# Moving the batch-0 mean spreading and centring off the Vector engine, folding the root buffer into q, and rescheduling the batch-1 hand-over

A Trainium2 kernel in raw Bass, reviewed for correctness before it was run.

## The reference

~~~python
import numpy as np
import jax
import jax.numpy as jnp
def _softmax(x, axis=-1):
    return jax.nn.softmax(x, axis=axis)
def _gelu(x):
    return jax.nn.gelu(x, approximate=True)
def _silu(x):
    return jax.nn.silu(x)
def _sigmoid(x):
    return jax.nn.sigmoid(x)
def _layernorm(x, axis=-1, eps=1e-05):
    m = jnp.mean(x, axis=axis, keepdims=True)
    v = jnp.var(x, axis=axis, keepdims=True)
    return (x - m) / jnp.sqrt(v + eps)
def _scatter_add(tgt, idx, src, axis=0):
    return tgt.at[idx].add(src)
def _segment_sum(src, seg, n):
    return jax.ops.segment_sum(src, seg, n)
kernel_name = 'mk_conv_preact_d1_conv_nhwc384_r2_3da043'
def setup_inputs(seed: int=0):
    np.random.seed(seed)
    _w = jnp.asarray
    def _rec_inputs():
        import jax
        import jax.numpy as jnp
        _gk = jax.random.key(seed)
        x = 0.0001064 + 1 * jax.random.normal(jax.random.fold_in(_gk, 1), (2, 128, 128, 192), jnp.float32)
        return x
    x = _rec_inputs()
    def _L0_conv_setup():
        import jax, jax.numpy as jnp
        import numpy as np
        WINDOW = (1, 5, 20)
        FILL = 1.0
        def box_sum(x, axis, w):
            if w == 1:
                return x
            lo = w // 2
            hi = w - lo - 1
            xm = jnp.moveaxis(x, axis, -1)
            shp = xm.shape
            xr = xm.reshape(-1, 1, shp[-1])
            k = jnp.ones((1, 1, w), x.dtype)
            y = jax.lax.conv_general_dilated(xr, k, window_strides=(1,), padding=[(lo, hi)])
            return jnp.moveaxis(y.reshape(shp), -1, axis)
        key = jax.random.key(seed)
        x = jax.random.normal(key, (2, 128, 128, 192), dtype=jnp.float32)
        return {'x': x}
    _L0_conv_all = _L0_conv_setup()
    _L0_conv_in = {k: v for k, v in _L0_conv_all.items() if k in ()}
    del _L0_conv_all
    return {'x': x}
def reference(x):
    import jax
    import jax.numpy as jnp
    def _L0_conv_ref(x):
        import jax, jax.numpy as jnp
        import numpy as np
        WINDOW = (1, 5, 20)
        FILL = 1.0
        def box_sum(x, axis, w):
            if w == 1:
                return x
            lo = w // 2
            hi = w - lo - 1
            xm = jnp.moveaxis(x, axis, -1)
            shp = xm.shape
            xr = xm.reshape(-1, 1, shp[-1])
            k = jnp.ones((1, 1, w), x.dtype)
            y = jax.lax.conv_general_dilated(xr, k, window_strides=(1,), padding=[(lo, hi)])
            return jnp.moveaxis(y.reshape(shp), -1, axis)
        w0, w1, w2 = WINDOW
        s = box_sum(box_sum(x, 1, w0), 2, w1)
        num = box_sum(s * s, 3, w2)
        d = box_sum(box_sum(box_sum(x * x, 1, w0), 2, w1), 3, w2)
        c0 = box_sum(jnp.ones((x.shape[1],), x.dtype), 0, w0)
        c1 = box_sum(jnp.ones((x.shape[2],), x.dtype), 0, w1)
        norm = c0[:, None] * c1[None, :]
        denum = d * norm[None, :, :, None]
        return jnp.nan_to_num(num / denum, nan=FILL)
    def _gn(v, G=32, eps=1e-05):
        B_, H_, W_, C_ = v.shape
        g = v.reshape(B_, H_, W_, G, C_ // G)
        m = jnp.mean(g, axis=(1, 2, 4), keepdims=True)
        s = jnp.var(g, axis=(1, 2, 4), keepdims=True)
        return ((g - m) / jnp.sqrt(s + eps)).reshape(v.shape)
    def _ln_c(v, eps=1e-06):
        m = jnp.mean(v, axis=-1, keepdims=True)
        s = jnp.var(v, axis=-1, keepdims=True)
        return (v - m) / jnp.sqrt(s + eps)
    def _ln_t(v, eps=1e-05):
        m = jnp.mean(v, axis=-1, keepdims=True)
        s = jnp.var(v, axis=-1, keepdims=True)
        return (v - m) / jnp.sqrt(s + eps)
    def _to_tokens(v):
        B_, H_, W_, C_ = v.shape
        return v.reshape(B_, H_ * W_, C_)
    def _from_tokens(t, like):
        return t.reshape(like.shape)
    x = x + _L0_conv_ref(_gn(x))
    return x
_drawn_inputs = setup_inputs
def setup_inputs(seed=0):
    import zlib
    import numpy as np
    out = dict(_drawn_inputs(seed))
    spreads = {}
    factors = {}
    for name, (base, spread) in spreads.items():
        noise = np.random.default_rng([zlib.crc32(name.encode()), seed]).standard_normal(out[name].shape)
        drawn = base * np.exp(spread * noise) if base else spread * noise
        out[name] = jnp.asarray(drawn.astype(out[name].dtype))
    for name, factor in factors.items():
        out[name] = (out[name] * factor).astype(out[name].dtype)
    return out
~~~

## The kernel before

This version passed the check below.

~~~python
from contextlib import ExitStack
import concourse.bass as bass
from concourse import mybir
F32 = mybir.dt.float32
ALU = mybir.AluOpType
ACT = mybir.ActivationFunctionType
AX = mybir.AxisListType
BATCH, ROWS, W, C = 2, 128, 128, 192
GROUPS = 32
GC = C // GROUPS
W_WIN, C_WIN = 5, 20
W_LO = W_WIN // 2
C_LO = C_WIN // 2
C_HI = C_WIN - C_LO - 1
EPS = 1e-5
TINY = 1e-26
CA = 128
CB = C - CA
NA = CA + C_LO
B0 = CA - C_HI - 1
NB = C - B0
PAIR = 2
STEP = 8
PPS = STEP // PAIR
STEPS = ROWS // STEP
TOTAL = BATCH * STEPS
PAIRS = STEPS * PPS
PCOLS = PAIR * C
TILES = PCOLS // 128
QUAD = 2
RING = 4
LEAD = 3
RAW = 10
SLOTS = RAW + STEPS
HOME = (RAW, 0)
LOADS = 8
LOAD_STEPS = STEPS // LOADS
BLOCK = 32
BLOCKS = ROWS // BLOCK
SPB = BLOCK // STEP
LATE_SETS = ((0, 3), (1, 2))
TRIPLES = (2 * BLOCKS, 2 * len(LATE_SETS))
COUNT = tuple(ROWS * GC // n for n in TRIPLES)
STATS_FROM = 7
STATS_STEPS = 4
MEAN_AT, VAR_AT = (STEPS - 1, 0), (STEPS - 1, 3)
def static(v):
    return isinstance(v, int)
def wait_count(eng, sem, count):
    if not static(count) or count > 0:
        eng.wait_ge(sem, count)
def window_ratio_kernel(nc, x, out):
    ctx = ExitStack()
    with ctx:
        sb = lambda name, shape: ctx.enter_context(nc.sbuf_tensor(name, shape, F32))
        ps = lambda name: ctx.enter_context(nc.psum_tensor(name, [128, 512], F32))
        sem = lambda name: ctx.enter_context(nc.semaphore(name))
        xs = sb("xs", [128, SLOTS * STEP, C])
        xc = sb("xc", [128, RING, PCOLS])
        xc2 = sb("xc2", [128, RING, PCOLS])
        s2 = [sb(f"s2_{i}", [128, PCOLS]) for i in range(2)]
        u = [sb(f"u_{i}", [128, PCOLS]) for i in range(2)]
        r0 = [sb(f"r0_{i}", [128, PCOLS]) for i in range(2)]
        q = [sb(f"q_{i}", [128, PCOLS]) for i in range(2)]
        t1 = sb("t1", [128, PPS, PCOLS])
        t2 = sb("t2", [128, QUAD, PCOLS])
        b5 = sb("b5", [128, W])
        b5d = sb("b5d", [128, W])
        b20a = sb("b20a", [128, NA])
        b20b = sb("b20b", [128, PAIR, NB])
        b20a_r = [sb(f"b20a_r{b}", [128, NA]) for b in range(BATCH)]
        b20b_r = [sb(f"b20b_r{b}", [128, PAIR, NB]) for b in range(BATCH)]
        mean_c = [sb(f"mean_c{b}", [128, C]) for b in range(BATCH)]
        averager = [sb(f"averager{b}", [128, 128]) for b in range(BATCH)]
        c1_row = sb("c1_row", [128, W])
        c1_mean = sb("c1_mean", [128, PCOLS])
        mean_tiles = sb("mean_tiles", [128, CA + 2 * CB])
        tiny_bias = sb("tiny_bias", [128, 1])
        triples = [sb(f"triples{b}", [128, GROUPS, TRIPLES[b], 3]) for b in range(BATCH)]
        dev = sb("dev", [128, GROUPS, TRIPLES[0]])
        mean_sum = sb("mean_sum", [128, GROUPS])
        dev_sum = sb("dev_sum", [128, GROUPS])
        m2_sum = sb("m2_sum", [128, GROUPS])
        ssq_c = sb("ssq_c", [128, CA + 2 * CB])
        inv_var = sb("inv_var", [128, 2])
        S = [ps("S0"), ps("S1")]
        U = [ps("U0"), ps("U1")]
        D = [ps("D0"), ps("D1")]
        N = [ps("N0"), ps("N1")]
        mean_ps = D[0][:, PCOLS:PCOLS + GROUPS]
        var_ps = D[1][:, PCOLS:PCOLS + 2]
        mean_tiles_ps = D[1][:, PCOLS + 2:PCOLS + 4]
        loaded0 = [sem(f"loaded0_{j}") for j in range(LOADS)]
        loaded1 = [sem(f"loaded1_{j}") for j in range(len(LATE_SETS))]
        raw_kept = sem("raw_kept")
        mean_tiles_ready = sem("mean_tiles_ready")
        mean_tiles_in_psum = sem("mean_tiles_in_psum")
        c1_mean_ready = sem("c1_mean_ready")
        raw_centred = sem("raw_centred")
        consts_ready = sem("consts_ready")
        pool_own = sem("pool_own")
        dve_own = sem("dve_own")
        mean_sum_ready = sem("mean_sum_ready")
        mean_in_psum = sem("mean_in_psum")
        ssq_ready = sem("ssq_ready")
        var_in_psum = sem("var_in_psum")
        mean_ready = sem("mean_ready")
        b20_ready = sem("b20_ready")
        xc_ready = sem("xc_ready")
        xc2_ready = sem("xc2_ready")
        s_ready = sem("s_ready")
        u_ready = sem("u_ready")
        s2_ready = sem("s2_ready")
        us_ready = sem("us_ready")
        d_ready = sem("d_ready")
        n_ready = sem("n_ready")
        r0_ready = sem("r0_ready")
        q_ready = sem("q_ready")
        measured = sem("measured")
        t1_ready = sem("t1_ready")
        t2_ready = sem("t2_ready")
        ratio_ready = sem("ratio_ready")
        out_ready = sem("out_ready")
        stored = [sem("stored0"), sem("stored1")]
        block = ctx.enter_context(nc.Block())
        def x_rows(n, b, pairs=1):
            return xs[:, bass.ds((n - b * PAIRS) * PAIR + HOME[b] * STEP, pairs * PAIR), :]
        def dram_rows(t, b, step, count):
            return t[b, bass.ds((step - b * STEPS) * STEP, count * STEP), :, :].rearrange("h w c -> w h c")
        def raw_box(n, pairs=1):
            flat = xs[:, 0:RAW * STEP, :].rearrange("p r c -> p (r c)")
            return flat[:, bass.ds(n * PCOLS, pairs * PCOLS)]
        def centre(eng, ops, n, k, b):
            wait_count(eng, s_ready, n - RING + 1)
            wait_count(eng, xc2_ready, n - RING + 1)
            for c0, c1 in ((0, CA), (CA, C)):
                to = xc[:, k % RING, PAIR * c0:PAIR * c1].rearrange("p (r c) -> p r c", r=PAIR)
                mean = mean_c[b][:, c0:c1].unsqueeze(1).to_broadcast([128, PAIR, c1 - c0])
                last = ops.tensor_tensor(to, x_rows(n, b)[:, :, c0:c1], mean, ALU.subtract)
            last.then_inc(xc_ready, 1)
        @block.sync
        def _(sp):
            for j in range(LOADS):
                sp.dma_start(x_rows(j * LOAD_STEPS * PPS, 0, LOAD_STEPS * PPS),
                             dram_rows(x, 0, j * LOAD_STEPS, LOAD_STEPS)).then_inc(loaded0[j], 16)
            def store(t, b, parity):
                sp.wait_ge(out_ready, (PPS // QUAD) * (t + 1))
                sp.dma_start(dram_rows(out, b, t, 1), x_rows(PPS * t, b, PPS)).then_inc(stored[parity], 16)
            def load1(t):
                arrived = next(loaded1[j] for j, blocks in enumerate(LATE_SETS) if t // SPB in blocks)
                sp.dma_start(x_rows(PAIRS + PPS * t, 1, PPS), dram_rows(x, 1, STEPS + t, 1)).then_inc(arrived, 16)
            for t in range(STEPS):
                if t < RAW:
                    sp.wait_ge(s2_ready, PPS * (t + 1))
                    load1(t)
                store(t, 0, t % 2)
                if 0 < t <= STEPS - RAW:
                    sp.wait_ge(stored[(t - 1) % 2], 16 * ((t - 1) // 2 + 1))
                    load1(RAW + t - 1)
            with sp.Fori(STEPS // 2, STEPS) as i:
                store(2 * i, 1, 0)
                store(2 * i + 1, 1, 1)
            for parity in range(2):
                sp.wait_ge(stored[parity], 16 * TOTAL // 2)
        def wait_loaded1(eng, j):
            eng.wait_ge(loaded1[j], 16 * SPB * len(LATE_SETS[j]))
        @block.gpsimd
        def _(pool):
            own = [0]
            def band(ap, conditions):
                nc.gpsimd.memset(ap, 1.0).then_inc(pool_own, 1)
                own[0] += 1
                for base, channel, pattern in conditions:
                    pool.wait_ge(pool_own, own[0])
                    nc.gpsimd.affine_select(out=ap, in_=ap, compare_op=ALU.is_ge, fill=0.0, base=base,
                                            pattern=pattern, channel_multiplier=channel)\
                      .then_inc(pool_own, 1)
                    own[0] += 1
            band(b5[:, :], [(W_LO, -1, [[1, W]]), (W_LO, 1, [[-1, W]])])
            band(b20a[:, :], [(C_HI, -1, [[1, NA]]), (C_LO, 1, [[-1, NA]])])
            band(b20b[:, :, :], [
                (B0 - CA + C_HI, -1, [[CB, PAIR], [1, NB]]), (CA - B0 + C_LO, 1, [[-CB, PAIR], [-1, NB]]),
                (0, 1, [[-CB, PAIR], [0, NB]]), (CB - 1, -1, [[CB, PAIR], [0, NB]])])
            pool.wait_ge(pool_own, own[0])
            nc.gpsimd.memset(averager[1][:, :], 1.0 / (TRIPLES[1] * 128))
            nc.gpsimd.memset(averager[0][:, :], 1.0 / (TRIPLES[0] * 128)).then_inc(consts_ready, 1)
            def centre_raw(n):
                box = raw_box(n, QUAD).rearrange("p (n w) -> p n w", n=QUAD)
                nc.gpsimd.tensor_tensor(box, box, c1_mean[:, :].unsqueeze(1).to_broadcast([128, QUAD, PCOLS]),
                                        ALU.subtract).then_inc(raw_centred, 1)
            def step(t, b, raw=False):
                for k in range(0, PPS, QUAD):
                    if raw:
                        centre_raw(PPS * t + k)
                    for m in range(k + QUAD, k + 2 * QUAD):
                        centre(pool, nc.gpsimd, PPS * t + m, m, b)
            for j in range(LOADS):
                pool.wait_ge(loaded0[j], 16)
            pool.wait_ge(raw_kept, PPS * RAW)
            pool.wait_ge(mean_ready, 1)
            pool.wait_ge(c1_mean_ready, 1)
            step(0, 0, True)
            with pool.Fori(1, RAW) as t:
                step(t, 0, True)
            with pool.Fori(RAW, STEPS - 1) as t:
                step(t, 0)
            for n in (PAIRS - 2, PAIRS - 1):
                centre(pool, nc.gpsimd, n, n, 0)
            for j in range(len(LATE_SETS)):
                wait_loaded1(pool, j)
            pool.wait_ge(mean_ready, 2)
            for n in (PAIRS, PAIRS + 1):
                centre(pool, nc.gpsimd, n, n, 1)
            with pool.Fori(STEPS, TOTAL - 1) as t:
                step(t, 1)
            for n in (2 * PAIRS - 2, 2 * PAIRS - 1):
                centre(pool, nc.gpsimd, n, n, 1)
        @block.scalar
        def _(act):
            def square_xc(t, buf):
                act.wait_ge(xc_ready, t + 1)
                wait_count(act, u_ready, PPS * (t - 1))
                nc.scalar.activation(xc2[buf][:, :, :], xc[buf][:, :, :], ACT.Square).then_inc(xc2_ready, 1)
            def first_stage(t, k, raw):
                n = PPS * t + k
                if raw:
                    act.wait_ge(raw_centred, (PPS // QUAD) * t + k // QUAD + 1)
                    source = raw_box(n)
                else:
                    act.wait_ge(s_ready, n + 1)
                    source = S[k % 2][:, 0:PCOLS]
                wait_count(act, n_ready, n - 1)
                nc.scalar.activation(s2[k % 2][:, :], source, ACT.Square).then_inc(s2_ready, 1)
                act.wait_ge(u_ready, n + 1)
                wait_count(act, d_ready, n - 1)
                nc.scalar.activation(u[k % 2][:, :], U[k % 2][:, 0:PCOLS], ACT.Copy).then_inc(us_ready, 1)
            def take_root(n, k):
                act.wait_ge(d_ready, n + 1)
                wait_count(act, q_ready, n - 1)
                nc.scalar.activation(r0[k % 2][:, :], D[k % 2][:, 0:PCOLS], ACT.Abs_reciprocal_sqrt,
                                     bias=tiny_bias[:, 0:1]).then_inc(r0_ready, 1)
            def square_root(n, k):
                act.wait_ge(r0_ready, n + 1)
                wait_count(act, t2_ready, n - 1)
                nc.scalar.activation(q[k % 2][:, :], r0[k % 2][:, :], ACT.Square).then_inc(q_ready, 1)
            def square_xc(n, k):
                act.wait_ge(xc_ready, n + 1)
                wait_count(act, u_ready, n - RING + 1)
                nc.scalar.activation(xc2[:, k % RING, :], xc[:, k % RING, :], ACT.Square).then_inc(xc2_ready, 1)
            def step(t, raw=False, to_raw=False, last=False):
                for k in range(PPS):
                    n = PPS * t + k
                    end = k == PPS - 1
                    if not (last and end):
                        first_stage(t + end, 0 if end else k + 1, to_raw if end else raw)
                    take_root(n, k)
                    if not (last and k + LEAD >= PPS):
                        square_xc(n + LEAD, k + LEAD)
                    square_root(n, k)
            act.wait_ge(consts_ready, 2)
            for n in range(PPS * RAW):
                act.wait_ge(s_ready, n + 1)
                nc.scalar.activation(raw_box(n), S[n % 2][:, 0:PCOLS], ACT.Copy).then_inc(raw_kept, 1)
            for n in range(LEAD):
                square_xc(n, n)
            first_stage(0, 0, True)
            step(0, True, True)
            with act.Fori(1, RAW - 1) as t:
                step(t, True, True)
            step(RAW - 1, True, False)
            with act.Fori(RAW, TOTAL - 1) as t:
                step(t)
            step(TOTAL - 1, last=True)
        @block.tensor
        def _(pe):
            def box5(bank, data, k, weights):
                for j in range(TILES):
                    tile = data[:, k % RING, 128 * j:128 * (j + 1)]
                    mm = nc.tensor.matmul(bank[k % 2][:, 128 * j:128 * (j + 1)], tile, weights[:, :],
                                          start=True, stop=True)
                return mm
            def box5_raw(n):
                for r in range(PAIR):
                    row, half = (HOME[0] * STEP) + PAIR * n + r, slice(CB * r, CB * (r + 1))
                    nc.tensor.matmul(S[n % 2][:, 128 * r:128 * (r + 1)], xs[:, row, 0:CA], b5[:, :],
                                     start=True, stop=True)
                    mm = nc.tensor.matmul(S[n % 2][half, 128 * PAIR:PCOLS], xs[:, row, CA:C], b5[:, :],
                                          start=True, stop=True)
                return mm
            def first_stage(n, k, raw):
                if not raw:
                    pe.wait_ge(xc_ready, n + 1)
                    wait_count(pe, s2_ready, n - 1)
                    box5(S, xc, k, b5).then_inc(s_ready, 1)
                pe.wait_ge(xc2_ready, n + 1)
                wait_count(pe, us_ready, n - 1)
                box5(U, xc2, k, b5d).then_inc(u_ready, 1)
            def box20(bank, data, b):
                o = bank[:, 0:PCOLS].rearrange("p (r c) -> p r c", r=PAIR)
                nc.tensor.matmul(o[:, 0, 0:NA], data[:, 0:128], b20a_r[b][:, :], start=True, stop=False,
                                 skip_group_check=True)
                nc.tensor.matmul(o[:, 1, 0:NA], data[:, 128:256], b20a_r[b][:, :], start=False, stop=False,
                                 skip_group_check=True)
                return nc.tensor.matmul(o[:, :, B0:C], data[:, 256:384], b20b_r[b][:, :, :], start=False, stop=True,
                                        skip_group_check=True)
            def second_stage(n, k, b, extra=None):
                pe.wait_ge(us_ready, n + 1)
                wait_count(pe, t1_ready, n - 1)
                mm = box20(D[k % 2], u[k % 2], b)
                if extra is not None:
                    mm = extra()
                mm.then_inc(d_ready, 1)
                pe.wait_ge(s2_ready, n + 1)
                wait_count(pe, t2_ready, n - 1)
                box20(N[k % 2], s2[k % 2], b).then_inc(n_ready, 1)
            def average_means(b):
                pe.wait_ge(mean_sum_ready, b + 1)
                return nc.tensor.matmul(mean_ps, averager[b][:, :], mean_sum[:, :], start=True, stop=True)
            def average_tiles(to, data):
                for j in range(2):
                    mm = nc.tensor.matmul(to[:, j:j + 1], data[:, 128 * j:128 * (j + 1)], averager[0][:, 0:1],
                                          start=True, stop=True)
                return mm
            def average_squares(b):
                pe.wait_ge(ssq_ready, b + 1)
                return average_tiles(var_ps, ssq_c)
            def step(t, b, raw=False, to_raw=False, last=False, extras=None):
                for k in range(PPS):
                    n = PPS * t + k
                    end = k == PPS - 1
                    if not (last and end):
                        first_stage(n + 1, k + 1, to_raw if end else raw)
                    second_stage(n, k, b, extras.get((t, k)) if extras else None)
            pe.wait_ge(consts_ready, 2)
            for n in range(PPS * RAW):
                if n % (PPS * LOAD_STEPS) == 0:
                    pe.wait_ge(loaded0[n // (PPS * LOAD_STEPS)], 16)
                wait_count(pe, raw_kept, n - 1)
                box5_raw(n).then_inc(s_ready, 1)
            average_means(0).then_inc(mean_in_psum, 1)
            pe.wait_ge(mean_tiles_ready, 1)
            average_tiles(mean_tiles_ps, mean_tiles).then_inc(mean_tiles_in_psum, 1)
            average_squares(0).then_inc(var_in_psum, 1)
            first_stage(0, 0, True)
            pe.wait_ge(b20_ready, 1)
            step(0, 0, True, True)
            with pe.Fori(1, RAW - 1) as t:
                step(t, 0, True, True)
            pe.wait_ge(raw_kept, PPS * RAW)
            step(RAW - 1, 0, True, False)
            with pe.Fori(RAW, MEAN_AT[0]) as t:
                step(t, 0)
            for t in range(MEAN_AT[0], STEPS):
                step(t, 0, extras={MEAN_AT: lambda: average_means(1), VAR_AT: lambda: average_squares(1)})
            pe.wait_ge(b20_ready, 2)
            with pe.Fori(STEPS, TOTAL - 1) as t:
                step(t, 1)
            step(TOTAL - 1, 1, last=True)
        @block.vector
        def _(dve):
            own = [0]
            def link(ins):
                own[0] += 1
                ins.then_inc(dve_own, 1)
                dve.wait_ge(dve_own, own[0])
            def measure(b, j, g0, count):
                for g in range(count):
                    home = HOME[b] * STEP
                    rows = xs[:, home:home + ROWS, bass.ds((g0 + g) * GC, GC)]\
                        .rearrange("p (a r) c -> p a r c", r=BLOCK)
                    if b:
                        first, second = LATE_SETS[j]
                        rows = rows[:, first:second + 1:second - first, :, :]
                    else:
                        rows = rows[:, j, :, :]
                    to = triples[b][:, bass.ds(g0 + g, 1), 2 * j:2 * j + 2, :]
                    last = nc.vector.bn_stats(to.rearrange("p g a b -> p (g a b)"), rows)
                return last
            def sum_means(b):
                nc.vector.tensor_reduce(mean_sum[:, :], triples[b][:, :, :, 1], AX.X, ALU.add)\
                  .then_inc(mean_sum_ready, 1)
            def spread_mean(b):
                mean_g = mean_ps.unsqueeze(2)
                nc.vector.tensor_copy(mean_c[b][:, :].rearrange("p (g c) -> p g c", g=GROUPS),
                                      mean_g.to_broadcast([128, GROUPS, GC])).then_inc(mean_ready, 1)
                link(nc.vector.tensor_tensor(dev[:, :, 0:TRIPLES[b]], triples[b][:, :, :, 1],
                                             mean_g.to_broadcast([128, GROUPS, TRIPLES[b]]), ALU.subtract))
            def sum_squares(b):
                d = dev[:, :, 0:TRIPLES[b]]
                link(nc.vector.tensor_tensor(d, d, d, ALU.mult))
                link(nc.vector.tensor_reduce(dev_sum[:, :], d, AX.X, ALU.add))
                link(nc.vector.tensor_reduce(m2_sum[:, :], triples[b][:, :, :, 2], AX.X, ALU.add))
                link(nc.vector.scalar_tensor_tensor(m2_sum[:, :], dev_sum[:, :], float(COUNT[b]), m2_sum[:, :],
                                                    ALU.mult, ALU.add))
                link(nc.vector.tensor_copy(ssq_c[:, 0:C].rearrange("p (g c) -> p g c", g=GROUPS),
                                           m2_sum[:, :].unsqueeze(2).to_broadcast([128, GROUPS, GC])))
                nc.vector.tensor_copy(ssq_c[:, C:C + CB], ssq_c[:, CA:C]).then_inc(ssq_ready, 1)
            def fold_variance(b):
                link(nc.vector.tensor_scalar(inv_var[:, :], var_ps, 1.0 / COUNT[0], EPS, ALU.mult, ALU.add))
                link(nc.vector.reciprocal(inv_var[:, :], inv_var[:, :]))
                nc.vector.tensor_scalar(b20a_r[b][:, :], b20a[:, :], inv_var[:, 0:1], None, ALU.mult)
                nc.vector.tensor_scalar(b20b_r[b][:, :, :], b20b[:, :, :], inv_var[:, 1:2], None, ALU.mult)\
                  .then_inc(b20_ready, 1)
            def quotient(n, k):
                dve.wait_ge(q_ready, n + 1)
                nc.vector.scalar_tensor_tensor(t1[:, k, :], D[k % 2][:, 0:PCOLS], -TINY, q[k % 2][:, :],
                                               ALU.add, ALU.mult).then_inc(t1_ready, 1)
                dve.wait_ge(n_ready, n + 1)
                nc.vector.scalar_tensor_tensor(t2[:, k % QUAD, :], N[k % 2][:, 0:PCOLS], TINY, q[k % 2][:, :],
                                               ALU.add, ALU.mult).then_inc(t2_ready, 1)
            def finish(t, n, k, b):
                flat = lambda a: a.rearrange("p a b -> p (a b)")
                ratio = flat(t1[:, k - QUAD + 1:k + 1, :])
                rows = flat(x_rows(n - QUAD + 1, b, QUAD))
                dve.wait_ge(t2_ready, n + 1)
                nc.vector.scalar_tensor_tensor(ratio, ratio, 2.0, flat(t2[:, :, :]), ALU.add, ALU.mult)\
                  .then_inc(ratio_ready, 1)
                dve.wait_ge(ratio_ready, (PPS // QUAD) * t + k // QUAD + 1)
                nc.vector.scalar_tensor_tensor(rows, ratio, 1.0, rows, ALU.min, ALU.add).then_inc(out_ready, 1)
            def step(t, b, before=None, after=None):
                for k in range(PPS):
                    n = PPS * t + k
                    if before and (t, k) in before:
                        before[t, k]()
                    quotient(n, k)
                    if after:
                        after(k)
                    if k % QUAD == QUAD - 1:
                        finish(t, n, k, b)
            def sum_and_spread_tiles():
                dve.wait_ge(mean_sum_ready, 1)
                link(nc.vector.tensor_copy(mean_tiles[:, 0:C].rearrange("p (g c) -> p g c", g=GROUPS),
                                           mean_sum[:, :].unsqueeze(2).to_broadcast([128, GROUPS, GC])))
                nc.vector.tensor_copy(mean_tiles[:, C:C + CB], mean_tiles[:, CA:C]).then_inc(mean_tiles_ready, 1)
            def spread_c1_mean():
                dve.wait_ge(mean_tiles_in_psum, 1)
                for j in range(TILES):
                    col = mean_tiles_ps[:, j // 2:j // 2 + 1]
                    last = nc.vector.tensor_scalar(c1_mean[:, 128 * j:128 * (j + 1)], c1_row[:, :], col, None,
                                                   ALU.mult)
                last.then_inc(c1_mean_ready, 1)
            nc.vector.memset(tiny_bias[:, :], -TINY)
            link(nc.vector.memset(c1_row[:, :], float(W_WIN)))
            for e in range(W_LO):
                for w in (e, W - 1 - e):
                    last = nc.vector.memset(c1_row[:, w:w + 1], float(W_LO + 1 + e))
            link(last)
            dve.wait_ge(consts_ready, 1)
            nc.vector.scalar_tensor_tensor(b5d[:, :], b5[:, :], -1.0, c1_row[:, :], ALU.mult, ALU.mult)\
              .then_inc(consts_ready, 1)
            for j in range(BLOCKS):
                for load in range(j * LOADS // BLOCKS, (j + 1) * LOADS // BLOCKS):
                    dve.wait_ge(loaded0[load], 16)
                last = measure(0, j, 0, GROUPS)
            link(last)
            sum_means(0)
            sum_and_spread_tiles()
            dve.wait_ge(mean_in_psum, 1)
            spread_mean(0)
            dve.wait_ge(mean_ready, 1)
            for n in range(QUAD):
                centre(dve, nc.vector, n, n, 0)
            spread_c1_mean()
            sum_squares(0)
            dve.wait_ge(var_in_psum, 1)
            fold_variance(0)
            with dve.Fori(0, STATS_FROM) as t:
                step(t, 0)
            share = GROUPS // (STATS_STEPS * PPS)
            for j in range(len(LATE_SETS)):
                wait_loaded1(dve, j)
                with dve.Fori(0, STATS_STEPS) as s:
                    step(STATS_FROM + STATS_STEPS * j + s, 0,
                         after=lambda k: measure(1, j, share * (PPS * s + k), share).then_inc(measured, 1))
            dve.wait_ge(measured, len(LATE_SETS) * STATS_STEPS * PPS)
            sum_means(1)
            def take_mean():
                dve.wait_ge(q_ready, PPS * MEAN_AT[0] + MEAN_AT[1] + 1)
                spread_mean(1)
            def take_variance():
                dve.wait_ge(q_ready, PPS * VAR_AT[0] + VAR_AT[1] + 1)
                fold_variance(1)
            for t in range(STATS_FROM + len(LATE_SETS) * STATS_STEPS, STEPS):
                step(t, 0, before={MEAN_AT: take_mean, (MEAN_AT[0], MEAN_AT[1] + 1): lambda: sum_squares(1),
                                   VAR_AT: take_variance})
            with dve.Fori(STEPS, TOTAL) as t:
                step(t, 1)
def kernel(x):
    import numpy as np
    import concourse.bacc as bacc
    from concourse.bass_utils import run_bass_kernel_spmd
    nc = bacc.Bacc("TRN2", target_bir_lowering=False, num_devices=1)
    x = np.ascontiguousarray(x)
    x_dram = nc.dram_tensor("x", x.shape, F32, kind="ExternalInput").ap()
    out_dram = nc.dram_tensor("out", x.shape, F32, kind="ExternalOutput").ap()
    window_ratio_kernel(nc, x_dram, out_dram)
    r = run_bass_kernel_spmd(nc, [{"x": x}], core_ids=[0])
    return r.results[0]["out"]
~~~

## The change

The change shortens the serial prologue and the hand-over between the two batches. The mean-times-window-count table becomes rank-one matmuls into the spare bank `N[1]`, copied out by the Scalar engine, and GpSimd centres the first pairs. The reciprocal root is squared in place in `q`, and the sums of squares go straight into `ssq_c`. At the last step of batch 0 the mean moves one pair later, the Vector engine takes statistics as soon as the matmul signals them, and the Scalar engine's look-ahead squares are redistributed. The sync queue issues late loads before the next store.

~~~diff
--- before.py
+++ after.py
@@ -42,9 +42,9 @@
 TRIPLES = (2 * BLOCKS, 2 * len(LATE_SETS))
 COUNT = tuple(ROWS * GC // n for n in TRIPLES)
 STATS_FROM = 7
 STATS_STEPS = 4
-MEAN_AT, VAR_AT = (STEPS - 1, 0), (STEPS - 1, 3)
+MEAN_AT, VAR_AT = (STEPS - 1, 1), (STEPS - 1, 3)
 def static(v):
     return isinstance(v, int)
 def wait_count(eng, sem, count):
     if not static(count) or count > 0:
@@ -59,9 +59,8 @@
         xc = sb("xc", [128, RING, PCOLS])
         xc2 = sb("xc2", [128, RING, PCOLS])
         s2 = [sb(f"s2_{i}", [128, PCOLS]) for i in range(2)]
         u = [sb(f"u_{i}", [128, PCOLS]) for i in range(2)]
-        r0 = [sb(f"r0_{i}", [128, PCOLS]) for i in range(2)]
         q = [sb(f"q_{i}", [128, PCOLS]) for i in range(2)]
         t1 = sb("t1", [128, PPS, PCOLS])
         t2 = sb("t2", [128, QUAD, PCOLS])
         b5 = sb("b5", [128, W])
@@ -73,29 +72,27 @@
         mean_c = [sb(f"mean_c{b}", [128, C]) for b in range(BATCH)]
         averager = [sb(f"averager{b}", [128, 128]) for b in range(BATCH)]
         c1_row = sb("c1_row", [128, W])
         c1_mean = sb("c1_mean", [128, PCOLS])
-        mean_tiles = sb("mean_tiles", [128, CA + 2 * CB])
         tiny_bias = sb("tiny_bias", [128, 1])
         triples = [sb(f"triples{b}", [128, GROUPS, TRIPLES[b], 3]) for b in range(BATCH)]
         dev = sb("dev", [128, GROUPS, TRIPLES[0]])
         mean_sum = sb("mean_sum", [128, GROUPS])
         dev_sum = sb("dev_sum", [128, GROUPS])
         m2_sum = sb("m2_sum", [128, GROUPS])
-        ssq_c = sb("ssq_c", [128, CA + 2 * CB])
+        ssq_c = sb("ssq_c", [128, C])
         inv_var = sb("inv_var", [128, 2])
         S = [ps("S0"), ps("S1")]
         U = [ps("U0"), ps("U1")]
         D = [ps("D0"), ps("D1")]
         N = [ps("N0"), ps("N1")]
-        mean_ps = D[0][:, PCOLS:PCOLS + GROUPS]
-        var_ps = D[1][:, PCOLS:PCOLS + 2]
-        mean_tiles_ps = D[1][:, PCOLS + 2:PCOLS + 4]
+        mean_ps = D[1][:, PCOLS:PCOLS + GROUPS]
+        var_ps = D[1][:, PCOLS + GROUPS:PCOLS + GROUPS + 2]
+        c1_mean_ps = N[1][:, 0:PCOLS]
         loaded0 = [sem(f"loaded0_{j}") for j in range(LOADS)]
         loaded1 = [sem(f"loaded1_{j}") for j in range(len(LATE_SETS))]
         raw_kept = sem("raw_kept")
-        mean_tiles_ready = sem("mean_tiles_ready")
-        mean_tiles_in_psum = sem("mean_tiles_in_psum")
+        c1_mean_in_psum = sem("c1_mean_in_psum")
         c1_mean_ready = sem("c1_mean_ready")
         raw_centred = sem("raw_centred")
         consts_ready = sem("consts_ready")
         pool_own = sem("pool_own")
@@ -152,12 +149,12 @@
             for t in range(STEPS):
                 if t < RAW:
                     sp.wait_ge(s2_ready, PPS * (t + 1))
                     load1(t)
-                store(t, 0, t % 2)
                 if 0 < t <= STEPS - RAW:
                     sp.wait_ge(stored[(t - 1) % 2], 16 * ((t - 1) // 2 + 1))
                     load1(RAW + t - 1)
+                store(t, 0, t % 2)
             with sp.Fori(STEPS // 2, STEPS) as i:
                 store(2 * i, 1, 0)
                 store(2 * i + 1, 1, 1)
             for parity in range(2):
@@ -197,8 +194,10 @@
             for j in range(LOADS):
                 pool.wait_ge(loaded0[j], 16)
             pool.wait_ge(raw_kept, PPS * RAW)
             pool.wait_ge(mean_ready, 1)
+            for n in range(QUAD):
+                centre(pool, nc.gpsimd, n, n, 0)
             pool.wait_ge(c1_mean_ready, 1)
             step(0, 0, True)
             with pool.Fori(1, RAW) as t:
                 step(t, 0, True)
@@ -235,43 +234,48 @@
                 wait_count(act, d_ready, n - 1)
                 nc.scalar.activation(u[k % 2][:, :], U[k % 2][:, 0:PCOLS], ACT.Copy).then_inc(us_ready, 1)
             def take_root(n, k):
                 act.wait_ge(d_ready, n + 1)
-                wait_count(act, q_ready, n - 1)
-                nc.scalar.activation(r0[k % 2][:, :], D[k % 2][:, 0:PCOLS], ACT.Abs_reciprocal_sqrt,
+                wait_count(act, t2_ready, n - 1)
+                nc.scalar.activation(q[k % 2][:, :], D[k % 2][:, 0:PCOLS], ACT.Abs_reciprocal_sqrt,
                                      bias=tiny_bias[:, 0:1]).then_inc(r0_ready, 1)
             def square_root(n, k):
                 act.wait_ge(r0_ready, n + 1)
-                wait_count(act, t2_ready, n - 1)
-                nc.scalar.activation(q[k % 2][:, :], r0[k % 2][:, :], ACT.Square).then_inc(q_ready, 1)
+                nc.scalar.activation(q[k % 2][:, :], q[k % 2][:, :], ACT.Square).then_inc(q_ready, 1)
             def square_xc(n, k):
                 act.wait_ge(xc_ready, n + 1)
                 wait_count(act, u_ready, n - RING + 1)
                 nc.scalar.activation(xc2[:, k % RING, :], xc[:, k % RING, :], ACT.Square).then_inc(xc2_ready, 1)
-            def step(t, raw=False, to_raw=False, last=False):
+            def step(t, raw=False, to_raw=False, last=False, ahead=None):
                 for k in range(PPS):
                     n = PPS * t + k
                     end = k == PPS - 1
                     if not (last and end):
                         first_stage(t + end, 0 if end else k + 1, to_raw if end else raw)
                     take_root(n, k)
-                    if not (last and k + LEAD >= PPS):
-                        square_xc(n + LEAD, k + LEAD)
+                    for m in ahead[k] if ahead else (k + LEAD,):
+                        square_xc(PPS * t + m, m)
                     square_root(n, k)
             act.wait_ge(consts_ready, 2)
+            nc.scalar.activation(q[0][:, 0:1], tiny_bias[:, 0:1], ACT.Abs_reciprocal_sqrt)
             for n in range(PPS * RAW):
                 act.wait_ge(s_ready, n + 1)
                 nc.scalar.activation(raw_box(n), S[n % 2][:, 0:PCOLS], ACT.Copy).then_inc(raw_kept, 1)
+            act.wait_ge(c1_mean_in_psum, 1)
+            nc.scalar.activation(c1_mean[:, :], c1_mean_ps, ACT.Copy).then_inc(c1_mean_ready, 1)
             for n in range(LEAD):
                 square_xc(n, n)
             first_stage(0, 0, True)
             step(0, True, True)
             with act.Fori(1, RAW - 1) as t:
                 step(t, True, True)
             step(RAW - 1, True, False)
-            with act.Fori(RAW, TOTAL - 1) as t:
+            with act.Fori(RAW, STEPS - 1) as t:
                 step(t)
-            step(TOTAL - 1, last=True)
+            step(STEPS - 1, ahead=((3,), (), (4,), (5, 6)))
+            with act.Fori(STEPS, TOTAL - 1) as t:
+                step(t)
+            step(TOTAL - 1, last=True, ahead=((3,), (), (), ()))
         @block.tensor
         def _(pe):
             def box5(bank, data, k, weights):
                 for j in range(TILES):
@@ -315,16 +319,24 @@
                 box20(N[k % 2], s2[k % 2], b).then_inc(n_ready, 1)
             def average_means(b):
                 pe.wait_ge(mean_sum_ready, b + 1)
                 return nc.tensor.matmul(mean_ps, averager[b][:, :], mean_sum[:, :], start=True, stop=True)
-            def average_tiles(to, data):
-                for j in range(2):
-                    mm = nc.tensor.matmul(to[:, j:j + 1], data[:, 128 * j:128 * (j + 1)], averager[0][:, 0:1],
+            def average_squares(b):
+                pe.wait_ge(ssq_ready, b + 1)
+                column = averager[0][:, 0:1]
+                nc.tensor.matmul(var_ps[:, 0:1], ssq_c[:, 0:CA], column, start=True, stop=True)
+                for r in range(PAIR):
+                    mm = nc.tensor.matmul(var_ps[CB * r:CB * (r + 1), 1:2], ssq_c[:, CA:C], column,
                                           start=True, stop=True)
                 return mm
-            def average_squares(b):
-                pe.wait_ge(ssq_ready, b + 1)
-                return average_tiles(var_ps, ssq_c)
+            def spread_c1_mean():
+                for r in range(PAIR):
+                    cols, half = slice(128 * r, 128 * (r + 1)), slice(CB * r, CB * (r + 1))
+                    nc.tensor.matmul(c1_mean_ps[:, cols], mean_c[0][0:1, 0:CA], c1_row[0:1, :],
+                                     start=True, stop=True)
+                    mm = nc.tensor.matmul(c1_mean_ps[half, 128 * PAIR:PCOLS], mean_c[0][0:1, CA:C], c1_row[0:1, :],
+                                          start=True, stop=True)
+                return mm
             def step(t, b, raw=False, to_raw=False, last=False, extras=None):
                 for k in range(PPS):
                     n = PPS * t + k
                     end = k == PPS - 1
@@ -337,12 +349,13 @@
                     pe.wait_ge(loaded0[n // (PPS * LOAD_STEPS)], 16)
                 wait_count(pe, raw_kept, n - 1)
                 box5_raw(n).then_inc(s_ready, 1)
             average_means(0).then_inc(mean_in_psum, 1)
-            pe.wait_ge(mean_tiles_ready, 1)
-            average_tiles(mean_tiles_ps, mean_tiles).then_inc(mean_tiles_in_psum, 1)
+            pe.wait_ge(mean_ready, 1)
+            spread_c1_mean().then_inc(c1_mean_in_psum, 1)
             average_squares(0).then_inc(var_in_psum, 1)
             first_stage(0, 0, True)
+            pe.wait_ge(c1_mean_ready, 1)
             pe.wait_ge(b20_ready, 1)
             step(0, 0, True, True)
             with pe.Fori(1, RAW - 1) as t:
                 step(t, 0, True, True)
@@ -375,27 +388,26 @@
                         rows = rows[:, j, :, :]
                     to = triples[b][:, bass.ds(g0 + g, 1), 2 * j:2 * j + 2, :]
                     last = nc.vector.bn_stats(to.rearrange("p g a b -> p (g a b)"), rows)
                 return last
-            def sum_means(b):
+            def sum_triples(b):
                 nc.vector.tensor_reduce(mean_sum[:, :], triples[b][:, :, :, 1], AX.X, ALU.add)\
                   .then_inc(mean_sum_ready, 1)
+                nc.vector.tensor_reduce(m2_sum[:, :], triples[b][:, :, :, 2], AX.X, ALU.add)
             def spread_mean(b):
                 mean_g = mean_ps.unsqueeze(2)
                 nc.vector.tensor_copy(mean_c[b][:, :].rearrange("p (g c) -> p g c", g=GROUPS),
                                       mean_g.to_broadcast([128, GROUPS, GC])).then_inc(mean_ready, 1)
                 link(nc.vector.tensor_tensor(dev[:, :, 0:TRIPLES[b]], triples[b][:, :, :, 1],
                                              mean_g.to_broadcast([128, GROUPS, TRIPLES[b]]), ALU.subtract))
             def sum_squares(b):
                 d = dev[:, :, 0:TRIPLES[b]]
+                by_channel = lambda a: a[:, :].unsqueeze(2).to_broadcast([128, GROUPS, GC])
                 link(nc.vector.tensor_tensor(d, d, d, ALU.mult))
                 link(nc.vector.tensor_reduce(dev_sum[:, :], d, AX.X, ALU.add))
-                link(nc.vector.tensor_reduce(m2_sum[:, :], triples[b][:, :, :, 2], AX.X, ALU.add))
-                link(nc.vector.scalar_tensor_tensor(m2_sum[:, :], dev_sum[:, :], float(COUNT[b]), m2_sum[:, :],
-                                                    ALU.mult, ALU.add))
-                link(nc.vector.tensor_copy(ssq_c[:, 0:C].rearrange("p (g c) -> p g c", g=GROUPS),
-                                           m2_sum[:, :].unsqueeze(2).to_broadcast([128, GROUPS, GC])))
-                nc.vector.tensor_copy(ssq_c[:, C:C + CB], ssq_c[:, CA:C]).then_inc(ssq_ready, 1)
+                nc.vector.scalar_tensor_tensor(ssq_c[:, :].rearrange("p (g c) -> p g c", g=GROUPS),
+                                               by_channel(dev_sum), float(COUNT[b]), by_channel(m2_sum),
+                                               ALU.mult, ALU.add).then_inc(ssq_ready, 1)
             def fold_variance(b):
                 link(nc.vector.tensor_scalar(inv_var[:, :], var_ps, 1.0 / COUNT[0], EPS, ALU.mult, ALU.add))
                 link(nc.vector.reciprocal(inv_var[:, :], inv_var[:, :]))
                 nc.vector.tensor_scalar(b20a_r[b][:, :], b20a[:, :], inv_var[:, 0:1], None, ALU.mult)
@@ -426,20 +438,8 @@
                     if after:
                         after(k)
                     if k % QUAD == QUAD - 1:
                         finish(t, n, k, b)
-            def sum_and_spread_tiles():
-                dve.wait_ge(mean_sum_ready, 1)
-                link(nc.vector.tensor_copy(mean_tiles[:, 0:C].rearrange("p (g c) -> p g c", g=GROUPS),
-                                           mean_sum[:, :].unsqueeze(2).to_broadcast([128, GROUPS, GC])))
-                nc.vector.tensor_copy(mean_tiles[:, C:C + CB], mean_tiles[:, CA:C]).then_inc(mean_tiles_ready, 1)
-            def spread_c1_mean():
-                dve.wait_ge(mean_tiles_in_psum, 1)
-                for j in range(TILES):
-                    col = mean_tiles_ps[:, j // 2:j // 2 + 1]
-                    last = nc.vector.tensor_scalar(c1_mean[:, 128 * j:128 * (j + 1)], c1_row[:, :], col, None,
-                                                   ALU.mult)
-                last.then_inc(c1_mean_ready, 1)
             nc.vector.memset(tiny_bias[:, :], -TINY)
             link(nc.vector.memset(c1_row[:, :], float(W_WIN)))
             for e in range(W_LO):
                 for w in (e, W - 1 - e):
@@ -452,16 +452,11 @@
                 for load in range(j * LOADS // BLOCKS, (j + 1) * LOADS // BLOCKS):
                     dve.wait_ge(loaded0[load], 16)
                 last = measure(0, j, 0, GROUPS)
             link(last)
-            sum_means(0)
-            sum_and_spread_tiles()
+            sum_triples(0)
             dve.wait_ge(mean_in_psum, 1)
             spread_mean(0)
-            dve.wait_ge(mean_ready, 1)
-            for n in range(QUAD):
-                centre(dve, nc.vector, n, n, 0)
-            spread_c1_mean()
             sum_squares(0)
             dve.wait_ge(var_in_psum, 1)
             fold_variance(0)
             with dve.Fori(0, STATS_FROM) as t:
@@ -472,14 +467,14 @@
                 with dve.Fori(0, STATS_STEPS) as s:
                     step(STATS_FROM + STATS_STEPS * j + s, 0,
                          after=lambda k: measure(1, j, share * (PPS * s + k), share).then_inc(measured, 1))
             dve.wait_ge(measured, len(LATE_SETS) * STATS_STEPS * PPS)
-            sum_means(1)
+            sum_triples(1)
             def take_mean():
-                dve.wait_ge(q_ready, PPS * MEAN_AT[0] + MEAN_AT[1] + 1)
+                dve.wait_ge(d_ready, PPS * MEAN_AT[0] + MEAN_AT[1] + 1)
                 spread_mean(1)
             def take_variance():
-                dve.wait_ge(q_ready, PPS * VAR_AT[0] + VAR_AT[1] + 1)
+                dve.wait_ge(d_ready, PPS * VAR_AT[0] + VAR_AT[1] + 1)
                 fold_variance(1)
             for t in range(STATS_FROM + len(LATE_SETS) * STATS_STEPS, STEPS):
                 step(t, 0, before={MEAN_AT: take_mean, (MEAN_AT[0], MEAN_AT[1] + 1): lambda: sum_squares(1),
                                    VAR_AT: take_variance})
~~~

## The check

The check is the build for the chip, then a run in the instruction-level simulator with its race detector on. The run must end, and the outputs must be finite and agree with the reference within bounds. The ways it can end:

A. it passes
B. a data race: two accesses to the same memory (SBUF, PSUM or DRAM) that nothing orders, a PSUM bank conflict among them
C. a semaphore race: a wait that different increments can meet, or an increment or clear that is not ordered with a wait and can change what the wait sees
D. deadlock or hang: instructions wait on each other for ever, whether the build finds the cycle, the simulator stops, or the run times out
E. NaN or inf turns up in an output or on the way
F. wrong values: finite, but they differ from the reference by more than the check allows
G. a read of memory that was never written or still holds another tile's data, or an access out of bounds
H. the build refuses the kernel: no space, an operand or instruction that the hardware rules do not allow, or a check of the builder such as low-precision accumulation
I. the chip stops the program with an error

## The review, before the run

**Least trusted: reads of bank `D[1]` in step 15.** `mean_ps` and `var_ps` now both lie in `D[1]`, at columns 384:416 and 416:418. The box sums for pairs 61 and 63 occupy columns 0:384 of the same bank.

For pair 61, PE signals `d_ready` = 62. Scalar's `take_root(61, 1)` waits on exactly that and reads `D[1][:, 0:PCOLS]`. `take_mean` now waits on the same value: `dve.wait_ge(d_ready, PPS * MEAN_AT[0] + MEAN_AT[1] + 1)`. It then reads `mean_ps` twice, in the `tensor_copy` and in the `dev` subtraction.

The old wait was on `q_ready`, which Scalar raises only after its read of D. Nothing now orders the two engines on that bank. `take_variance` has the same shape at `d_ready` = 64, against `take_root(63)`.

The columns are disjoint and both sides read. The Trainium skill's page "PSUM — Partial Sum Buffer" nevertheless counts a Scalar read beside a Vector read in one bank and quadrant as a collision, even at disjoint columns.

Overlap is likely. After `q_ready` = 61, Vector runs two 384-column PSUM operations, roughly 1 µs, and reaches `take_mean`. Scalar runs two operations of `first_stage(62)`, roughly 0.9 µs, and starts `take_root(61)`. At 63 both may be released by the same increment. Elsewhere D is read by Vector only after `q_ready`, or in the prologue before `b20_ready` is raised, which PE awaits before step 0, so these two places are the only unordered ones.

**Other places, worked through:**
- `q` in place: `take_root(n)` waits for `t2_ready` ≥ n-1, so both Vector reads of pair n-2 are done. `square_root` waits for `r0_ready` ≥ n+1. The warm-up write to `q[0][:, 0:1]` precedes increments that PE consumes before `d_ready` = 1. Its value is about 1e13, finite and overwritten.
- `N[1]` as `c1_mean_ps`: PE writes it after `mean_ready` = 1, Scalar reads it after `c1_mean_in_psum`, and PE waits for `c1_mean_ready` before step 0 reuses it. All 384 columns and both 64-partition halves are written, in the layout of `box5_raw`.
- Prologue `D[1]`: `average_squares(0)` waits for `ssq_ready`, raised after Vector's mean reads. `b20_ready` protects the first `box20` into `D[1]`.
- Step 15 PE writes: pair 61 needs `t1_ready` ≥ 60. Pair 63 needs ≥ 62, raised after `spread_mean(1)`. The `start=True` extras follow a finished group, so clearing the bits loses no sum.
- `m2_sum` has no own increment, but later linked Vector instructions complete before it is read. `tiny_bias` already relied on this. Its batch-1 overwrite follows `var_in_psum`.
- Variance: 8·128·96 = 98304 = 128·128·6, the group size. Column 1 is written in both halves.
- `xc_ready`: GpSimd now gives 0 and 1, then 2 to 5 in step 0, without gap or repeat.
- Look-ahead: step 14 ends at square 62, step 15 does 63, 64, 65 and 66, and step 16 starts at 67. The last step does only 127.
- Deadlock at the hand-over: `square_xc(64)` needs mean 2, which needs `d_ready` = 62 and quotient 60. Scalar has supplied everything for both by the end of k=1. `d_ready` = 64 needs `ssq_ready` = 2, issued before quotient 62. No cycle.
- Sync queue: at t the wait is for store t-1, already issued. Load 10+t-1 overwrites only that store's slot. Load 15 needs store 5, so `loaded1[0]` fills while Vector waits after step 6.
- Build: K=1 fp32 matmuls start at partition 0, and output halves start at 0 and 64. The `scalar_tensor_tensor` operands are all [128, 32, 6]. No removed name is still used.

The main uncertainty is whether the detector treats two unordered reads of one bank as a conflict. If it looks only at pairs with a write, the version passes.

Chances: A 0.39, B 0.48, C 0.02, D 0.03, E 0.01, F 0.02, G 0.01, H 0.03, I 0.01.

Forecast: B

## The result

The version failed with a data race.

~~~text
PsumBankConflict: PSUM bank conflict (core 0): Activation READ(D1) and the earlier DVE READ(D1) both use PSUM bank 5, partitions 0-31, and nothing orders them: the earlier instruction is DVE instruction #396 and engine Activation is only synchronized with DVE instructions through #391. Two engines may not access one 2048-byte PSUM bank within the same 32-partition quadrant at the same time, reads included and whether or not their bytes overlap (here partitions 0-127 on DVE and 0-127 on Activation): the bank is one single-ported RAM per partition and the hardware does not arbitrate. On trn2 the NEFF runs to completion and NRT reports TRAINIUM_NC_ERROR_TYPE_PSUM_COLLISION (NRT_EXEC_COMPLETED_WITH_ERR, code 1004), a colliding read can return corrupted data and a colliding Activation or DVE write is mostly dropped; measured for every pairing of a PE write, an Activation read or write and a DVE read or write in one block, clean across quadrants and across banks. Order the two with a semaphore wait, or put them on different banks. (neuron-cc's scheduler fences such pairs, in a pass concourse does not run; Tile serializes the accesses to each PSUM bank.)
Prior Instruction I-2638 : DVE TensorTensor out=[dt.float32@dev_set:[[256, 128], [8, 32], [1, 4]]] in=[dt.float32@triples1_set+1:[[384, 128], [3, 128]], dt.float32@D1_set+384:[[512, 128], [1, 32], [0, 4]]] op=AluOpType.subtract  update:S[dve_own]++1
Current Instruction I-1019 : ACT Activation wait:S[t2_ready]>=60 out=[dt.float32@q_1_set:[[384, 128], [1, 384]]] in=[dt.float32@D1_set:[[512, 128], [1, 384]], dt.float32@tiny_bias_set:[[1, 128], [1, 1]], 1, 0] func=ActivationFunctionType.Abs_reciprocal_sqrt  update:S[r0_ready]++1
~~~

## The repair

A later version passed the same check. Against the failing version:

~~~diff
--- before.py
+++ after.py
@@ -470,10 +470,10 @@
             dve.wait_ge(measured, len(LATE_SETS) * STATS_STEPS * PPS)
             sum_triples(1)
             def take_mean():
-                dve.wait_ge(d_ready, PPS * MEAN_AT[0] + MEAN_AT[1] + 1)
+                dve.wait_ge(r0_ready, PPS * MEAN_AT[0] + MEAN_AT[1] + 1)
                 spread_mean(1)
             def take_variance():
-                dve.wait_ge(d_ready, PPS * VAR_AT[0] + VAR_AT[1] + 1)
+                dve.wait_ge(r0_ready, PPS * VAR_AT[0] + VAR_AT[1] + 1)
                 fold_variance(1)
             for t in range(STATS_FROM + len(LATE_SETS) * STATS_STEPS, STEPS):
                 step(t, 0, before={MEAN_AT: take_mean, (MEAN_AT[0], MEAN_AT[1] + 1): lambda: sum_squares(1),
~~~

## Why

**The fault.** The change replaced the semaphore that lets the Vector engine read the batch statistics from PSUM. `take_mean` and `take_variance` used to wait on `q_ready`; in the failing version both wait on `d_ready`:

`dve.wait_ge(d_ready, PPS * MEAN_AT[0] + MEAN_AT[1] + 1)`

The matmuls raise `d_ready`. The increment shows that PE has finished the box sum and the extra matmul in `D[k % 2]`. It does not show that the Scalar engine has read that box sum: `take_root` waits on the same increment (`act.wait_ge(d_ready, n + 1)`) and then reads `D[k % 2][:, 0:PCOLS]`. One increment therefore releases two readers of one bank.

**The arithmetic.** `MEAN_AT` is (15, 1), so `take_mean` waits for `d_ready` ≥ 4·15 + 1 + 1 = 62. The Scalar instruction in the message carries `wait:S[t2_ready]>=60`. `take_root` waits for `t2_ready` ≥ n-1, so n = 61, which is step 15, k = 1. It too waits for `d_ready` ≥ 62. It reads `D1_set` from column 0, 384 columns wide.

The Vector instruction is the subtraction in `spread_mean(1)`. It reads `triples1_set+1` and `D1_set+384`, and it writes `dev` as 32 × 4. `mean_ps` starts at column 384 of `D[1]`, so the columns are disjoint, but the bank and all four quadrants are shared.

Scalar's direct order on Vector at this point is its `t2_ready` ≥ 60, which counts pairs up to 59. The mean reads come after `quotient(60)` in Vector's order, so that wait does not cover them. Neither do the Vector increments that PE awaits before `d_ready` = 62, `t1_ready` ≥ 60 and `mean_sum_ready` ≥ 2, which are raised before `quotient(60)`. In the other direction, Vector has `q_ready` ≥ 61 from `quotient(60)` and the new `d_ready` ≥ 62, and neither covers `take_root(61)`. Neither read is ordered after the other. The message says the same: Scalar is synchronised with Vector only through #391, and the reading instruction is #396.

In the earlier version `q_ready` kept the two reads in order. Scalar raises `q_ready` in `square_root`, which waits for `r0_ready`, which `take_root` raises. A Vector read behind `q_ready` therefore comes after Scalar's read of that bank.

**The repair.** Both waits become `r0_ready` with the same counts. `take_root` attaches `r0_ready` to the instruction that reads D, so the increment means that read has completed. `spread_mean(1)` now follows `take_root(61)`, which removes the reported pair.

The next Scalar read of `D[1]`, `take_root(63)`, needs `d_ready` = 64. PE issues that box sum only after `t1_ready` ≥ 62, that is, after `quotient(61)`, which Vector issues behind the mean reads. The other side is therefore ordered as well.

This is a real ordering and not a way round the detector. It is also earlier than `q_ready`, because the in-place `square_root` touches only `q` and need not be awaited.

The second repaired line does the same for `take_variance`. There, `fold_variance(1)` and `take_root(63)` were both released by `d_ready` = 64 and both read `D[1]`. The tool's message names one conflict, so no run shows the second. By the same rule it is the same fault. Repairing only the first line was not run.

**Unrelated lines.** The move of `mean_ps` to `D[1]` and of `MEAN_AT` to k = 1 decides which bank and which pair appear in the message. Both remain in the version that passed. The in-place `q`, the rank-one `c1_mean` matmuls, GpSimd's centring, the direct write to `ssq_c`, the Scalar look-ahead and the sync queue's order also remain unchanged there.

What the evidence does not settle is how far the two reads overlapped in simulated time.

## On a chip

Yes, if the two reads coincide on a chip. The skill page "PSUM — Partial Sum Buffer" reports that a Scalar read beside a Vector read in one bank and quadrant raises `PSUM_COLLISION` (status 1004) even at disjoint columns, and that colliding reads mostly return wrong data, which here would reach the batch-1 mean, `dev` or `q`. Whether they would coincide in this kernel on hardware is not shown.

## The review in hindsight

The review forecast the failure and named the exact pair: `take_root(61, 1)` against the reads in `spread_mean(1)`. The deciding step was to ask what each increment proves: "The old wait was on `q_ready`, which Scalar raises only after its read of D. Nothing now orders the two engines on that bank." It also found the second place, `take_variance` at `d_ready` = 64, which the repair changes too. Its claim that these are "the only unordered ones" fits the later version, which passed with just those two waits altered.

The remaining doubt was whether "the detector treats two unordered reads of one bank as a conflict". The tool's text settles it: "reads included and whether or not their bytes overlap". The review had already cited the hardware rule that says the same, so 0.39 for a pass was generous.

The microsecond estimate under "Overlap is likely" was not needed for the forecast. The message objects that "nothing orders them" and cites the synchronisation reached, not a measured overlap. The estimate bears only on the risk on a chip.

## What to carry to other kernels

When a wait is moved to an earlier semaphore to save time, list every engine that the old semaphore had already seen finish with the bank, and check that the new one still covers each. A producer's "ready" increment that releases two consumers on different engines does not by itself order them against each other. If both access one PSUM bank and quadrant and nothing else orders them, that is a conflict, even for two reads of disjoint columns. If a shorter wait is wanted, look first at the increment attached to the other engine's own access to the bank, as `r0_ready` is here, and check separately that the other engine's next access to that bank waits for yours.
